# A change to a kernel

A Trainium2 kernel in raw Bass. Each change is traced through the code before it is run; then its result is given, and at the end why.

## The inputs

From the reference program:

~~~python
kernel_name = 'mk_flamingo_gated_d2_seqx_r2_f53e9f'
~~~

The reference program's inputs, by name, type and shape:

~~~text
x: float32 [8, 512, 512]
ctx_1024: float32 [8, 120, 512]
mask_BxS2_ik0: int32 [8, 120]
g_xattn: float32 [2]
g_ffn: float32 [2]
L0_xattn_W_q: float32 [512, 512]
L0_xattn_W_k: float32 [512, 512]
L0_xattn_W_v: float32 [512, 512]
L0_xattn_W_o: float32 [512, 512]
L0_ffn_Wc: float32 [512, 32, 4]
L0_ffn_bc: float32 [32, 4]
L0_ffn_W1: float32 [32, 4, 512, 32]
L0_ffn_b1: float32 [32, 4, 32]
L0_ffn_W2: float32 [32, 4, 512, 32]
L0_ffn_b2: float32 [32, 4, 512]
L1_xattn_Wq: float32 [512, 512]
L1_xattn_bq: float32 [512]
L1_xattn_Wk: float32 [512, 512]
L1_xattn_bk: float32 [512]
L1_xattn_Wv: float32 [512, 512]
L1_xattn_bv: float32 [512]
L1_xattn_Wo: float32 [512, 512]
L1_xattn_bo: float32 [512]
L1_ffn_W_r: float32 [512, 512]
L1_ffn_W_k: float32 [512, 512]
L1_ffn_W_v: float32 [512, 512]
L1_ffn_mu_r: float32 [512]
L1_ffn_mu_k: float32 [512]
~~~

## The kernel

This version passes the check below. Parts that the changes do not touch are left out, as marked.

~~~python
from contextlib import ExitStack
import concourse.bass as bass
import numpy as np
from concourse import mybir
ALU = mybir.AluOpType
ACT = mybir.ActivationFunctionType
AX = mybir.AxisListType
F32 = mybir.dt.float32
F32R = mybir.dt.float32r
I32 = mybir.dt.int32
P = 128
B, T, D = 8, 512, 512
S2 = 120
H, DK = 16, 32
C = D // P
NT = T // P
HJ = P // DK
ES, EF, G = 128, 32, 32
NG = B * T // G
GB = T // G
GT = P // G
NTILE = B * NT
EJ = P // EF
EK = ES // EJ
EPS = 1e-5
SCALE = 1.0 / float(np.sqrt(np.float32(DK)))
# ... lines 27 to 33 stand in the diff
class Steps:
    def __init__(self, eng, sem, base=0):
        self.eng, self.sem, self.base, self.n = eng, sem, base, 0
    def count(self, ins):
        ins.then_inc(self.sem, 1)
        self.n += 1
    def link(self, ins):
        self.count(ins)
        self.eng.wait_ge(self.sem, self.base + self.n)
def tools(nc, ctx):
    def sb(name, shape, dt=F32):
        return ctx.enter_context(nc.sbuf_tensor(name, shape, dt))
# ... lines 46 to 48 left out
    def sem(name):
        sems.append(nc.alloc_semaphore(name=name))
        return sems[-1]
# ... lines 52 to 56 left out
def three_passes(pe, out, lhs, rhs, ready=None):
    for c in range(C):
        if ready is not None:
            ready(c)
        (ah, al), (bh, bl) = lhs(c), rhs(c)
        pe.matmul(out, ah, bh, start=(c == 0), stop=False)
        pe.matmul(out, ah, bl, start=False, stop=False)
        last = pe.matmul(out, al, bh, start=False, stop=(c == C - 1))
    return last
def keys_and_values(nc, ctx_t, weights, biases, mask, kh_d, kl_d, km_d, v_d):
    N = B * S2
    HALF = N // 2
    with ExitStack() as ctx:
        sb, banks, sem = tools(nc, ctx)
# ... lines 71 to 75 left out
        kh, kl = sb("kv_kh", [P, 2, HALF], F32R), sb("kv_kl", [P, 2, HALF], F32R)
# ... lines 77 to 81 left out
        full, free = [sem(f"kv_full{i}") for i in range(2)], [sem(f"kv_free{i}") for i in range(2)]
# ... lines 83 to 88 left out
        bank = [ps["kv_p0"], ps["kv_p1"]]
        units = [(lay, kind, u) for lay in range(2) for kind in "kv" for u in range(8)]
        SPLITS = {4: 1, 8: 2, 16: 3}
        with nc.Block() as block:
            @block.sync
            def _(sp):
# ... lines 95 to 99 left out
                sp.dma_start(bv[:, :], biases[1].partition_broadcast(S2)).then_inc(bias_in, 16)
                sp.dma_start(mask_i[:, :], mask.rearrange("b s -> (b s)").partition_broadcast(P)).then_inc(mask_in, 16)
                nk = nv = 0
                for n, (lay, kind, u) in enumerate(units):
                    sp.wait_ge(free[n % 2], n // 2 + 1)
                    if kind == "k":
                        m, half = u // 2, u % 2
                        rows, cols = slice(m * P, (m + 1) * P), slice(half * HALF, (half + 1) * HALF)
                        sp.dma_start(kh_d[lay][rows, cols], f(kh[:, nk % 2, :])).then_inc(k_st[nk % 2], 16)
                        sp.dma_start(kl_d[lay][rows, cols], f(kl[:, nk % 2, :])).then_inc(k_st[nk % 2], 16)
                        if lay:
                            sp.wait_ge(km_done, u + 1)
                            sp.dma_start(km_d[rows, cols], f(km[:, u % 2, :])).then_inc(km_st[u % 2], 16)
                        nk += 1
                    else:
                        sp.dma_start(v_d[lay][u * S2:(u + 1) * S2, :], vo[:, nv % 2, :]).then_inc(v_st[nv % 2], 16)
# ... lines 116 to 131 left out
            def _(act):
                def high_parts(i):
                    act.wait_ge(w_in[i], 16)
                    for c in range(C):
                        act.activation(wh[:, i, c], raw[:, i, c], ACT.Copy).then_inc(hi_done, 1)
                high_parts(0)
                for c in range(C):
                    act.wait_ge(ctx_in[c], 16)
                    act.activation(ch[:, c], craw[:, c], ACT.Copy).then_inc(hi_done, 1)
# ... lines 141 to 157 left out
            def _(dve):
# ... lines 159 to 172 left out
                def stand_ins(u):
# ... lines 174 to 179 left out
                    for b in range(B // 2):
                        cols = slice(b * S2, (b + 1) * S2)
                        ins = dve.scalar_tensor_tensor(
                            out=km[:, k, cols], in0=dropped[:, half * HALF + b * S2:half * HALF + (b + 1) * S2],
                            scalar=mean[:, k, b:b + 1], in1=kept[:, k, cols], op0=ALU.mult, op1=ALU.add)
                    ins.then_inc(km_done, 1)
# ... lines 186 to 188 left out
                for n, (lay, kind, u) in enumerate(units):
# ... lines 190 to 195 left out
                    src = bank[n % 2]
# ... lines 197 to 219 left out
            def _(pe):
                for n, (lay, kind, u) in enumerate(units):
# ... lines 222 to 225 left out
                    if kind == "k":
                        m, half = u // 2, u % 2
                        cols = slice(half * HALF, (half + 1) * HALF)
# ... lines 229 to 233 left out
                    else:
                        cols = slice(u * S2, (u + 1) * S2)
# ... lines 236 to 239 left out
class Uses:
    def __init__(self, before, turn, last, after=(), first=None):
        self.before, self.turn, self.last, self.after = before, turn, last, after
        self.first = turn if first is None else first
    def n(self, i, kind, k):
        known = i is None or isinstance(i, int)
        names = {None: self.before, 0: self.first, B - 1: self.last, B: self.after}.get(i, self.turn) \
            if known else self.turn
        at = [x for x, name in enumerate(names) if name == kind][k]
        if i is None:
            return at
        at += len(self.before)
        if known and i == 0:
            return at
        if known and i == B:
            return at + len(self.first) + len(self.turn) * (B - 2) + len(self.last)
        return i * len(self.turn) + (at + len(self.first) - len(self.turn))
def attention(nc, lay, io):
    route, merge = lay == 0, lay == 1
    if route:
        TP = Uses(["ln1"] * 2, ["ln2"] * 2 + ["ln1"] * 2 + ["bc"] * 2 + ["chosen"] * 2,
                  ["ln2"] * 2 + ["bc"] * 2 + ["chosen"] * 2, ["ln2"] * 2 + ["chosen"] * 2, ["ln1"] * 2 + ["bc"] * 2)
        PJ = Uses(["q"] * 2, ["pv"] * 2 + ["q"] * 2 + ["o"] * 2, ["pv"] * 2 + ["o"] * 2)
        MT = Uses(["mt"], ["logits", "mt"], ["logits"], ["logits"], ["mt"])
    else:
        TP = Uses(["ln1"] * 2, ["ln1"] * 2 + ["bc"] * 2, ["bc"] * 2)
        PJ = Uses(["merge", "merge", "q", "q"], ["merge", "pv", "merge", "pv", "q", "q", "o", "o"],
                  ["pv", "pv", "o", "o"])
        MT = Uses(["mt"], ["mt"], [])
    SC = Uses(["max"] * 8, ["score"] * 8 + ["max"] * 8, ["score"] * 8)
# ... lines 270 to 274 left out
    with ExitStack() as ctx:
        sb, banks, sem = tools(nc, ctx)
        n_ = lambda s: f"a{lay}_{s}"
        wqh, wql = sb(n_("wqh"), [P, C, D], F32R), sb(n_("wql"), [P, C, D], F32R)
        woh, wol = sb(n_("woh"), [P, C, D], F32R), sb(n_("wol"), [P, C, D], F32R)
        ident, mhalf = sb(n_("ident"), [P, P]), sb(n_("mhalf"), [P, NT])
        gate = sb(n_("gate"), [P, 2])
        x2 = sb(n_("x2"), [P, 2, NT, D])
        xn = sb(n_("xn"), [P, NT, D])
        stats, mv = sb(n_("stats"), [P, NT, 6]), sb(n_("mv"), [P, NT, 2])
        mark = sb(n_("mark"), [P, NT + 1])
# ... lines 286 to 300 stand in the diff
        raw_q, raw_o = pvs[:, :, :], x2[:, 1]
        if route:
            wch, wcl = sb(n_("wch"), [P, C, ES], F32R), sb(n_("wcl"), [P, C, ES], F32R)
            bcol, tie = sb(n_("bcol"), [P, 1]), sb(n_("tie"), [P, G])
            lg, gmax = sb(n_("lg"), [P, T]), sb(n_("gmax"), [P, GB])
            perm = sb(n_("perm"), [P, T])
            chosen = sb(n_("chosen"), [P, 2, ES])
        else:
            bq = sb(n_("bq"), [P, C])
            mcol_i = sb(n_("mcol_i"), [S2, B], I32)
            bo, b2 = sb(n_("bo"), [P, D]), xn[:, 0, :]
            b2h, b2l = sb(n_("b2h"), [ES, D], F32R), sb(n_("b2l"), [ES, D], F32R)
            mall_i = xn[0:S2, 2:4].rearrange("p c t -> p (c t)")[:, 0:B * S2].bitcast(I32)
            mall_f = pr[:, :, :].rearrange("p h t -> p (h t)")[:, 0:B * S2]
            mall = sb(n_("mall"), [S2, B])
            kscale, kbias, kcur = sb(n_("kscale"), [S2, B]), sb(n_("kbias"), [S2, B]), sb(n_("kcur"), [S2, 2])
            rp = sb(n_("rp"), [ES, 2, RG, D])
            permb = sb(n_("permb"), [ES, T], F32R)
        ps = banks(*(n_(b) for b in ("sc0", "sc1", "tp0", "tp1", "pj0", "pj1", "sm", "x")))
        bank = {k: ps[n_(k)] for k in ("sc0", "sc1", "tp0", "tp1", "pj0", "pj1", "sm", "x")}
        full = {k: sem(n_("full_" + k)) for k in bank}
        free = {k: sem(n_("free_" + k)) for k in bank}
        x_in, x_st = ([sem(n_(f"{k}{t}")) for t in range(NT if merge else 1)] for k in ("x_in", "x_st"))
        k_in, kbd_in, v_in = sem(n_("k_in")), sem(n_("kbd_in")), sem(n_("v_in"))
        w_in = [sem(n_(f"w_in{i}")) for i in range(3)]
        c_in = sem(n_("c_in"))
        w_hi, w_lo, const = sem(n_("w_hi")), sem(n_("w_lo")), sem(n_("const"))
# ... lines 328 to 334 stand in the diff
            chosen_st = [sem(n_(f"chosen_st{i}")) for i in range(2)]
            permed, step = sem(n_("permed")), sem(n_("step"))
        else:
            kcur_done, bo_gated, bo_added = sem(n_("kcur_done")), sem(n_("bo_gated")), sem(n_("bo_added"))
# ... lines 339 to 342 left out
        first_turn = lambda i: isinstance(i, int) and i == 0
# ... lines 344 to 347 left out
        def turns(eng, turn, last=1):
# ... lines 349 to 356 left out
        with nc.Block() as block:
            @block.sync
            def _(sp):
                rows = lambda w: w.rearrange("(c p) n -> p c n", p=P)
                def load_x(j):
                    for t, x_in_ in enumerate(x_in):
                        ts = slice(t, t + 1) if merge else slice(0, NT)
                        sp.dma_start(x2[:, j % 2, ts], io["x"][j].rearrange("(t p) d -> p t d", p=P)[:, ts])\
# ... lines 365 to 373 stand in the diff
                    for a in range(HJ):
                        sp.dma_start(f(kbd[a * DK:(a + 1) * DK, :, a * S2:(a + 1) * S2]), src[a][:, :, cols])\
                          .then_inc(kbd_in, 16)
                def load_v(j):
                    sp.dma_start(v[:, :], io["v"][bass.ds(j * S2, S2), :]).then_inc(v_in, 16)
                def load_experts(j, t):
                    for a in range(2):
                        sp.dma_start(rp[:, a], io["rp"][bass.ds(j * GB + t * GT + a * RG, RG)].rearrange(
                            "n e d -> e n d")).then_inc(rp_in[a], 16)
                def load_spare(j, t):
                    sp.dma_start(spare[t], io["rp"][bass.ds(j * GB + t * GT, GT)].rearrange("n e d -> e n d"))\
# ... lines 385 to 400 stand in the diff
                if route:
                    load_x(0)
                sp.dma_start(gate[:, 0:1], io["gate"].partition_broadcast(P)).then_inc(c_in, 16)
                sp.dma_start(gate[:, 1:2], io["gate_before"].partition_broadcast(P)).then_inc(c_in, 16)
                if route:
                    sp.dma_start(bcol[:, :], io["bc"].rearrange("(p a) -> p a", a=1)).then_inc(c_in, 16)
                    sp.dma_start(tie[:, :], io["tie"].partition_broadcast(P)).then_inc(c_in, 16)
                    sp.dma_start(xn[:, 0, :].rearrange("p (c n) -> p c n", c=C), rows(io["wc"])).then_inc(w_in[2], 16)
# ... lines 409 to 412 left out
                else:
                    sp.dma_start(bq[:, :], io["bq"]).then_inc(c_in, 16)
                    sp.dma_start(bo[:, :], io["bo"].partition_broadcast(P)).then_inc(c_in, 16)
                    sp.dma_start(mcol_i[:, :], io["mask_t"]).then_inc(c_in, 16)
                    sp.dma_start(mall_i, io["mask"].rearrange("b s -> (b s)").partition_broadcast(S2))\
                      .then_inc(c_in, 16)
                    sp.dma_start(b2, io["b2"]).then_inc(c_in, 16)
# ... lines 420 to 422 left out
                    for t in range(1, NT):
                        sp.wait_ge(full[f"pj{(t - 1) % 2}"], PJ.n(None, "merge", (t - 1) // 2) + 1)
# ... lines 425 to 432 left out
                if merge:
                    load_x(1)
                    sp.wait_ge(full["pj1"], PJ.n(None, "merge", 1) + 1)
                    load_perm(1)
                    load_experts(1, 0)
                    for k in range(2):
# ... lines 439 to 446 stand in the diff
                      .then_inc(xn_st, 16)
                def store_perm(i):
                    sp.wait_ge(permed, i)
                    sp.dma_start(io["perm"][:, bass.ds((i - 1) * T, T)], perm[:, :]).then_inc(perm_st, 16)
                def store_chosen(i, ts):
                    for t in ts:
                        sp.wait_ge(free[f"tp{t % 2}"], TP.n(i, "chosen", t // 2) + 1)
                        sp.dma_start(io["chosen"][:, (i - 1) * NT + t], chosen[:, t % 2]).then_inc(chosen_st[t % 2], 16)
                def turn(i):
                    last, tail = last_turn(i), route and not first_turn(i)
# ... lines 457 to 459 left out
                            sp.wait_ge(xn2, NT * i)
                            sp.sem_inc(step, 1)
                            sp.wait_ge(x_st[0], 16 * i)
                        load_x(i + 1)
                    if tail:
                        store_normed(i)
                    if not last:
                        load_max_keys(i + 1)
                        if merge:
                            sp.wait_ge(full["pj0"], PJ.n(i, "merge", 0) + 1)
                            load_experts(i + 1, 2)
                    if tail:
                        store_perm(i)
                    if not last:
                        for k in range(2):
                            sp.wait_ge(full[f"sc{k}"], SC.n(i, "score", 7) + 1)
                        load_keys(i + 1)
                        if ahead:
                            sp.wait_ge(full["pj1"], PJ.n(i, "merge", 1) + 1)
                            load_perm(i + 2)
                            load_experts(i + 2, 0)
                        for k in range(2):
                            sp.wait_ge(full[f"pj{k}"], PJ.n(i, "pv", 1) + 1)
                        load_v(i + 1)
                        if ahead:
# ... lines 485 to 491 stand in the diff
                            load_spare(i + 2, 1)
# ... lines 493 to 500 stand in the diff
                            sp.wait_ge(free[f"pj{k}"], PJ.n(i, "o", 1) + 1)
                        sp.dma_start(io["x_out"][i].rearrange("(t p) d -> p t d", p=P), x2[:, i % 2])\
# ... lines 503 to 510 stand in the diff
                        if not last and not (isinstance(i, int) and i == B - 2):
                            for t in range(NT):
                                sp.wait_ge(x_st[t], 16 * (i + 1))
                                sp.dma_start(x2[:, i % 2, t], io["x"][i + 2].rearrange("(t p) d -> p t d", p=P)[:, t])\
# ... lines 515 to 528 left out
            def _(pool):
                steps = Steps(pool, fchain)
                steps.link(pool.memset(ident[:, :], 0.0))
                steps.link(pool.affine_select(out=ident[:, :], in_=ident[:, :], compare_op=ALU.not_equal, fill=1.0,
                                              base=0, pattern=[[-1, P]], channel_multiplier=1))
# ... lines 534 to 540 stand in the diff
                    pool.tensor_tensor(rstd[:, which, :], ve[:, which, :], mhalf[:, :], ALU.pow).then_inc(rstd_done, 1)
                power(0, 0)
                steps.link(pool.memset(pick[:, :, :], 0.0))
                for g in range(HJ):
                    steps.link(pool.memset(pick[:, g].rearrange("p (a b) -> p a b", b=HJ)[:, :, g:g + 1], 1.0))
                steps.link(pool.memset(part[:, :], -1.0))
                for j in range(HJ):
                    steps.link(pool.memset(part[j * DK:j * DK + C], 0.0))
                spread = ao[:, 0, :].rearrange("p (g c) -> p g c", g=C)
                steps.link(pool.memset(spread, 0.0))
                for g in range(C):
                    view = spread[:, g].rearrange("p (j i) -> p j i", i=DK)
                    for row in (g, C + g):
                        steps.link(pool.affine_select(out=view, in_=view, compare_op=ALU.not_equal, fill=1.0,
# ... lines 555 to 560 stand in the diff
                        pool.wait_ge(xn1, NT * j + t + 1)
                        pool.tensor_tensor(x2[:, j % 2, t], x2[:, j % 2, t], bo[:, :], ALU.add).then_inc(bo_added, 1)
                if merge:
                    pool.wait_ge(w_lo, 2 * C + 1)
                    pool.wait_ge(bo_gated, 1)
                    add_bias(0)
                def turn(i):
# ... lines 568 to 571 left out
                    if route and not first_turn(i):
# ... lines 573 to 577 left out
                    for g in range(C):
                        pool.wait_ge(a_hi, C * i + g + 1)
                        pool.tensor_tensor(atl[:, g], ao[:, g % AR], f(ath[:, g]), ALU.subtract).then_inc(a_lo, 1)
# ... lines 581 to 584 left out
            def _(act):
                act.wait_ge(c_in, 16 * (4 if route else 7))
                act.activation(gate[:, :], gate[:, :], ACT.Tanh).then_inc(w_hi, 1)
                if route:
                    act.wait_ge(w_in[2], 16)
                    act.activation(wch[:, :, :], xn[:, 0, :].rearrange("p (c n) -> p c n", c=C), ACT.Copy)\
                       .then_inc(w_hi, 1)
                else:
                    act.activation(b2h[:, :], b2, ACT.Copy).then_inc(w_hi, 1)
                for i, (hi, raw) in enumerate(((wqh, raw_q), (woh, raw_o))):
                    act.wait_ge(w_in[i], 16)
                    for c in range(C):
                        act.activation(hi[:, c], raw[:, c], ACT.Copy).then_inc(w_hi, 1)
                def transposed(i, which, chunks=range(C)):
                    for c in chunks:
                        kind = "ln1" if which == 1 else "ln2"
                        act.wait_ge(full[f"tp{c % 2}"], TP.n(i, kind, c // 2) + 1)
                        act.activation(xth[:, c], bank[f"tp{c % 2}"][:, :], ACT.Copy).then_inc(xt_hi, 1)
                def queries(i, j, ms):
                    for m in ms:
                        act.wait_ge(full[f"pj{m % 2}"], PJ.n(i, "q", m // 2) + 1)
                        act.activation(qh[:, m], bank[f"pj{m % 2}"][:, :], ACT.Identity,
# ... lines 607 to 613 stand in the diff
                act.wait_ge(w_lo, 2 * C + 1)
                def turn(i):
                    last = last_turn(i)
                    def exp(h):
                        act.wait_ge(full[f"sc{h % 2}"], SC.n(i, "score", h // 2) + 1)
                        if h >= RING:
                            g = (h - RING) // HJ
                            act.wait_ge(full[f"pj{g % 2}"], PJ.n(i, "pv", g // 2) + 1)
                        src = bank[f"sc{h % 2}"][0:S2, :]
                        if merge:
                            act.activation(pr[:, h % RING, :], src, ACT.Exp, scale=kcur[:, 0:1], bias=kcur[:, 1:2])\
                               .then_inc(free[f"sc{h % 2}"], 1)
                        else:
                            act.activation(pr[:, h % RING, :], src, ACT.Exp, scale=SCALE)\
                               .then_inc(free[f"sc{h % 2}"], 1)
                    def values(g):
                        act.wait_ge(full[f"pj{g % 2}"], PJ.n(i, "pv", g // 2) + 1)
                        act.activation(pvs[:, g], bank[f"pj{g % 2}"][:, :], ACT.Copy).then_inc(free[f"pj{g % 2}"], 1)
# ... lines 632 to 638 left out
                    if route and not first_turn(i):
# ... lines 640 to 650 left out
                    for g in range(C):
                        act.wait_ge(free[f"tp{g % 2}"], TP.n(i, "bc", g // 2) + 1)
                        act.activation(ath[:, g], ao[:, g % AR], ACT.Copy).then_inc(a_hi, 1)
# ... lines 654 to 661 left out
            def _(dve):
# ... lines 663 to 688 left out
                def norm(steps, x, which, count, done, stored=None, ins=None):
                    if ins is None:
                        ins = statistics(steps, x, 0)
                        for t in range(1, NT):
                            ins = dve.bn_stats(stats[:, t, :], x[:, t, :])
                    steps.link(ins)
                    steps.count(dve.memset(mark[:, NT:NT + 1], 0.0))
                    for t in range(NT):
                        ins = dve.bn_aggr(mv[:, t, :], stats[:, t, :])
                    steps.link(ins)
# ... lines 699 to 705 left out
                def merged(steps, i, j, t):
                    dve.wait_ge(x_in[t], 16 * (j + 1))
                    dve.wait_ge(full[f"pj{t % 2}"], PJ.n(i, "merge", t // 2) + 1)
                    xt = x2[:, j % 2, t]
                    dve.scalar_tensor_tensor(out=xt, in0=bank[f"pj{t % 2}"][:, :], scalar=gate[:, 1:2], in1=xt,
                                             op0=ALU.mult, op1=ALU.add).then_inc(free[f"pj{t % 2}"], 1)
                    dve.wait_ge(free[f"pj{t % 2}"], PJ.n(i, "merge", t // 2) + 1)
# ... lines 713 to 719 left out
                def queries(i, j, ms):
                    for m in ms:
                        dve.wait_ge(q_hi, C * j + m + 1)
                        src, dst = bank[f"pj{m % 2}"][:, :], ql[:, m]
                        if merge:
                            ins = dve.scalar_tensor_tensor(out=dst, in0=src, scalar=bq[:, m:m + 1], in1=f(qh[:, m]),
                                                           op0=ALU.add, op1=ALU.subtract)
                        else:
                            ins = dve.tensor_tensor(dst, src, f(qh[:, m]), ALU.subtract)
                        ins.then_inc(free[f"pj{m % 2}"], 1)
# ... lines 730 to 736 stand in the diff
                    dve.wait_ge(x_in[0], 16)
                ins = None
                for t in range(NT if merge else 0):
                    ins = merged(steps, None, 0, t)
                    if t == 2:
                        split_weight(0)
                norm(steps, x2[:, 0], 0, 0, xn1, ins=ins)
# ... lines 744 to 754 left out
                def normed_tail(steps, i):
                    for k in range(2):
                        dve.wait_ge(free[f"pj{k}"], PJ.n(i - 1, "o", 1) + 1)
                    norm(steps, x2[:, (i - 1) % 2], 1, norms_before(i, 2), xn2)
                    transposed(i, 2)
                def choose(steps, i):
                    dve.wait_ge(full["x"], MT.n(i, "logits", 0) + 1)
# ... lines 762 to 766 left out
                    dve.wait_ge(free["x"], MT.n(i, "logits", 0) + 1)
                    steps.link(dve.tensor_reduce(gmax[:, :], grouped(lg[:, :]), AX.X, ALU.max))
# ... lines 769 to 781 left out
                def turn(i):
# ... lines 783 to 786 left out
                    if not last:
# ... lines 788 to 790 left out
                        ins = [merged(steps, i, j, t) for t in range(NT)][-1] if merge else None
# ... lines 792 to 801 left out
                    for g in range(C):
# ... lines 803 to 805 left out
                        dve.wait_ge(free[f"pj{g % 2}"], PJ.n(i, "pv", g // 2) + 1)
# ... lines 807 to 812 left out
                    for t in range(NT):
# ... lines 814 to 818 left out
                        dve.wait_ge(full[f"pj{t % 2}"], PJ.n(i, "o", t // 2) + 1)
# ... lines 820 to 822 left out
                        dve.scalar_tensor_tensor(out=xt, in0=bank[f"pj{t % 2}"][:, :], scalar=gate[:, 0:1], in1=xt,
                                                 op0=ALU.mult, op1=ALU.add).then_inc(free[f"pj{t % 2}"], 1)
# ... lines 825 to 831 left out
            def _(pe):
                def transposes(i, which, chunks=range(C)):
# ... lines 834 to 838 left out
                    for c in chunks:
                        u = TP.n(i, kind, c // 2)
                        pe.wait_ge(free[f"tp{c % 2}"], u)
                        for t in range(NT):
                            last = pe.transpose(bank[f"tp{c % 2}"][:, t * P:(t + 1) * P], xn[:, t, c * P:(c + 1) * P],
                                                ident[:, :])
# ... lines 845 to 847 left out
                def queries(i, ms):
                    for m in ms:
                        pe.wait_ge(free[f"pj{m % 2}"], PJ.n(i, "q", m // 2))
                        cols = slice(m * P, (m + 1) * P)
                        three_passes(pe, bank[f"pj{m % 2}"][:, :],
                                     lambda c: (wqh[:, c, cols], wql[:, c, cols]),
                                     lambda c: (xth[:, c, :], xtl[:, c, :]),
                                     transposed(i, "ln1") if m == 0 else None).then_inc(full[f"pj{m % 2}"], 1)
                def max_tile(i, j, k):
                    m, t = k // NT, k % NT
                    pe.wait_ge(free[f"sc{k % 2}"], SC.n(i, "max", k // 2))
                    if t == 0:
                        pe.wait_ge(q_hi, C * j + m + 1)
                    out = bank[f"sc{k % 2}"][:, 0:HJ * S2]
                    pe.matmul(out, qh[:, m, t * P:(t + 1) * P], kbd[:, m, :], start=True, stop=True)\
                      .then_inc(full[f"sc{k % 2}"], 1)
# ... lines 864 to 872 stand in the diff
                    pe.wait_ge(free[f"pj{t % 2}"], PJ.n(i, "merge", t // 2))
                    out = bank[f"pj{t % 2}"]
                    cols = slice(t * P, (t + 1) * P)
                    pe.matmul(out[:, :], permb[:, cols], b2h[:, :], start=True, stop=False, skip_group_check=True)
                    pe.matmul(out[:, :], permb[:, cols], b2l[:, :], start=False, stop=False, skip_group_check=True)
# ... lines 878 to 889 left out
                    last.then_inc(full[f"pj{t % 2}"], 1)
# ... lines 891 to 899 left out
                pe.wait_ge(kbd_in, 16 * HJ)
# ... lines 901 to 906 left out
                def logits(i):
                    pe.wait_ge(free["x"], MT.n(i, "logits", 0))
# ... lines 909 to 911 left out
                def choices(i, ts):
                    for t in ts:
                        pe.wait_ge(permed, i)
                        pe.wait_ge(free[f"tp{t % 2}"], TP.n(i, "chosen", t // 2))
                        pe.transpose(bank[f"tp{t % 2}"][:, 0:ES], perm[:, t * P:(t + 1) * P], ident[:, :])\
                          .then_inc(full[f"tp{t % 2}"], 1)
# ... lines 918 to 926 stand in the diff
                            pe.wait_ge(free[f"sc{k}"], SC.n(i, "score", h // 2) + 1)
                        pe.wait_ge(free[f"pj{g % 2}"], PJ.n(i, "pv", g // 2))
                        if g == 0:
                            pe.wait_ge(free["sm"], SM.n(i, "sum", 0))
                        for a in range(HJ):
                            ins = pe.matmul(bank["sm"][a * DK:(a + 1) * DK, :], pick[:, g, :],
                                            pr[:, (HJ * g + a) % RING, :], start=(g == 0), stop=(g == C - 1),
                                            skip_group_check=True)
                        if g == C - 1:
                            ins.then_inc(full["sm"], 1)
                        for a in range(HJ):
                            h = HJ * g + a
                            ins = pe.matmul(bank[f"pj{g % 2}"][a * DK:(a + 1) * DK, :], v[:, h * DK:(h + 1) * DK],
                                            pr[:, h % RING, :], start=True, stop=True)
                        ins.then_inc(full[f"pj{g % 2}"], 1)
# ... lines 942 to 946 left out
                          .then_inc(full[f"tp{g % 2}"], 1)
                    merging = merge and not last_
                    def merge_(t):
# ... lines 950 to 979 stand in the diff
                        transposes(i, 1, EARLY)
                    values(3)
                    if not last_:
# ... lines 983 to 989 left out
                    if not last_:
                        pe.wait_ge(kbd_in, 16 * HJ * (i + 2))
                    for t in range(NT):
                        if tail:
                            choices(i, CHOSEN[t])
                        pe.wait_ge(free[f"pj{t % 2}"], PJ.n(i, "o", t // 2))
                        out, cols = bank[f"pj{t % 2}"][:, :], slice(t * P, (t + 1) * P)
                        maxes = MAXES[t]
                        for m in range(C):
                            if t == 0:
                                pe.wait_ge(a_lo, C * i + m + 1)
                            pe.matmul(out, ath[:, m, cols], woh[:, m, :], start=(m == 0), stop=False)
                            pe.matmul(out, ath[:, m, cols], wol[:, m, :], start=False, stop=False)
                            ins = pe.matmul(out, atl[:, m, cols], woh[:, m, :], start=False, stop=(m == C - 1))
                            if m == C - 1:
                                ins.then_inc(full[f"pj{t % 2}"], 1)
# ... lines 1006 to 1016 left out
def experts(nc, io):
# ... lines 1018 to 1020 left out
    with ExitStack() as outer:
        inner = outer.enter_context(nc.sbuf_tensor("e_inner", [P, EK, NG], F32))
        with ExitStack() as ctx:
# ... lines 1024 to 1045 left out
            with nc.Block() as block:
                @block.sync
                def _(sp):
# ... lines 1049 to 1062 left out
                    sp.dma_start(b1[:, :], io["b1"]).then_inc(b1_in, 16)
# ... lines 1064 to 1075 left out
                def _(act):
                    def turn(c, tiles):
                        for g in range(NG4):
                            act.wait_ge(full[f"e_g{g}"], GU * c)
                        for q in range(4):
                            act.wait_ge(raw_in[q % 2], 16 * (2 * c + q // 2 + 1))
                            act.activation(xh[:, q * XQ:(q + 1) * XQ], raw[:, q % 2], ACT.Copy).then_inc(x_hi, 1)
# ... lines 1083 to 1152 left out
                def _(pe):
                    with pe.Fori(0, C) as c:
# ... lines 1155 to 1169 left out
                        for w in range(WG):
                            k = w % NW
                            pe.wait_ge(free[f"e_h{k}"], WU * c + w // NW)
                            for b in range(4):
                                for a in range(EJ):
                                    e = (4 * w + b) * EJ + a
                                    ins = pe.matmul(bank[f"e_h{k}"][a * EF:(a + 1) * EF, b * NG:(b + 1) * NG],
                                                    w1[:, e, :], gt[:, e, :], start=True, stop=True,
                                                    skip_group_check=True)
                            ins.then_inc(full[f"e_h{k}"], 1)
        with ExitStack() as ctx:
# ... lines 1181 to 1191 left out
            with nc.Block() as block:
# ... lines 1193 to 1236 left out
                def _(dve):
                    dve.wait_ge(zero, 1)
                    def spread(u, s):
                        for a in range(EJ):
                            rows = slice(a * EF, (a + 1) * EF)
# ... lines 1242 to 1269 left out
def feed_forward(nc, io):
# ... lines 1271 to 1278 left out
    with ExitStack() as ctx:
        sb, banks, sem = tools(nc, ctx)
        wh, wl = sb("f_wh", [P, 3, C, D], F32R), sb("f_wl", [P, 3, C, D], F32R)
        ident, mhalf = sb("f_ident", [P, P]), sb("f_mhalf", [P, NT])
# ... lines 1283 to 1292 left out
        kh, kl = sb("f_kh", [P, C, T], F32R), sb("f_kl", [P, C, T], F32R)
        th, tmp = sb("f_th", [P, NT, D]), sb("f_tmp", [P, 2, D])
        names = [f"f_{a}{b}" for a in "tkrv" for b in range(2)]
        bank = banks(*names)
        full, free = {k: sem(k + "_full") for k in names}, {k: sem(k + "_free") for k in names}
# ... lines 1298 to 1305 left out
        with nc.Block() as block:
            @block.sync
            def _(sp):
                def load_x(j):
                    sp.dma_start(x4[:, j % 4], io["x"][j].rearrange("(t p) d -> p t d", p=P)).then_inc(x_in, 16)
                load_x(0)
                for i in range(2):
                    sp.dma_start(mu[:, i, :], io["mu"][i]).then_inc(c_in, 16)
                sp.dma_start(gate[:, :], io["gate"].partition_broadcast(P)).then_inc(c_in, 16)
                for i in range(3):
                    sp.dma_start(raws[i], io["w"][i].rearrange("(c p) n -> p c n", p=P)).then_inc(w_in[i], 16)
                sp.wait_ge(x_in, 16)
                load_x(1)
                def turn(i):
# ... lines 1320 to 1325 left out
                    sp.dma_start(io["out"][i].rearrange("(t p) d -> p t d", p=P), x4[:, i % 4]).then_inc(x_st, 16)
# ... lines 1327 to 1332 left out
            def _(pool):
                steps = Steps(pool, fchain)
                steps.link(pool.memset(ident[:, :], 0.0))
                pool.affine_select(out=ident[:, :], in_=ident[:, :], compare_op=ALU.not_equal, fill=1.0, base=0,
                                   pattern=[[-1, P]], channel_multiplier=1)
# ... lines 1338 to 1366 left out
            def _(act):
                def high_parts(i):
                    act.wait_ge(w_in[i], 16)
                    for c in range(C):
                        act.activation(wh[:, i, c], raws[i][:, c], ACT.Copy).then_inc(w_hi, 1)
# ... lines 1372 to 1375 left out
                def transposed(i):
                    for c, k in enumerate(TURN_BANK):
                        act.wait_ge(full[k], turned(i, c) + 1)
                        act.activation(xt[:, c, 1:T + 1], bank[k][:, :], ACT.Copy).then_inc(free[k], 1)
# ... lines 1380 to 1418 left out
            def _(dve):
# ... lines 1420 to 1427 left out
                def norm(steps, x, j):
                    steps.count(dve.memset(mark[:, :], 0.0))
                    for t in range(NT):
                        ins = dve.bn_stats(stats[:, t, :], x[:, t, :])
                    steps.link(ins)
                    steps.count(dve.memset(mark[:, :], 0.0))
                    for t in range(NT):
                        ins = dve.bn_aggr(mv[:, t, :], stats[:, t, :])
# ... lines 1436 to 1488 left out
            def _(pe):
# ... lines 1490 to 1500 left out
                def turn(i):
                    pe.wait_ge(mix_lo[0], C * (i + 1))
                    for m in range(C):
                        cols = slice(m * P, (m + 1) * P)
# ... lines 1505 to 1512 left out
                    for t in range(NT):
                        cols = slice(t * P, (t + 1) * P)
# ... lines 1515 to 1520 left out
                    for t in range(NT):
                        cols = slice(t * P, (t + 1) * P)
# ... lines 1523 to 1581 left out
~~~

## The check

Each version is built for the chip and then run in the instruction-level simulator with its race detector on. The run must end, and the outputs must be finite and agree with the reference within bounds. A version can fail by a data race, a semaphore race, a deadlock, NaN or inf, wrong values, a read of memory that it has not written, or a refusal by the build. The simulator fills memory that was never written with NaN and refuses most reads of bytes that still belong to an earlier tile.

## Change 1, to the kernel above

~~~diff
--- before.py
+++ after.py
@@ -27,7 +27,6 @@
 BIG = 1e30
 RG = 2
 RING = 8
-STACK = 3 * DK + 1
 def f(ap):
     return ap.bitcast(F32)
 LN_STEPS = 4
@@ -286,15 +285,15 @@
         ve, rstd = sb(n_("ve"), [P, 2, NT]), sb(n_("rstd"), [P, 2, NT])
         xth, xtl = sb(n_("xth"), [P, C, T], F32R), sb(n_("xtl"), [P, C, T], F32R)
         qh, ql = sb(n_("qh"), [P, C, T], F32R), sb(n_("ql"), [P, C, T], F32R)
-        qs = sb(n_("qs"), [STACK, H, T], F32R)
-        ks = sb(n_("ks"), [STACK, H, S2], F32R)
+        kh, kl = sb(n_("kh"), [P, C, S2], F32R), sb(n_("kl"), [P, C, S2], F32R)
+        mpick = sb(n_("mpick"), [P, C, S2], F32R)
         kbd = sb(n_("kbd"), [P, C, HJ * S2], F32R)
         v = sb(n_("v"), [S2, D])
         pick = sb(n_("pick"), [S2, HJ, DK])
         bc = sb(n_("bc"), [P, C, P], F32R)
         part = sb(n_("part"), [P, 1])
         pr = sb(n_("pr"), [S2, RING, T])
-        mx, mt = sb(n_("mx"), [P, NT, H]), sb(n_("mt"), [H, T], F32R)
+        mx, mt = sb(n_("mx"), [P, NT, HJ, DK]), sb(n_("mt"), [P, T], F32R)
         rs, rx = sb(n_("rs"), [P, T]), sb(n_("rx"), [P, T], F32R)
         pvs, ao = sb(n_("pvs"), [P, C, T]), sb(n_("ao"), [P, AR, T])
         ath, atl = sb(n_("ath"), [P, C, T], F32R), sb(n_("atl"), [P, C, T], F32R)
@@ -328,7 +327,6 @@
         ve_done, rstd_done = sem(n_("ve_done")), sem(n_("rstd_done"))
         xn1, xn2 = sem(n_("xn1")), sem(n_("xn2"))
         xt_hi, q_hi, a_hi, a_lo = sem(n_("xt_hi")), sem(n_("q_hi")), sem(n_("a_hi")), sem(n_("a_lo"))
-        q_stacked, m_stacked = sem(n_("q_stacked")), sem(n_("m_stacked"))
         dchain, fchain = sem(n_("dchain")), sem(n_("fchain"))
         if route:
             xn_st, perm_st = sem(n_("xn_st")), sem(n_("perm_st"))
@@ -365,9 +363,8 @@
                           .then_inc(x_in_, 16)
                 def load_keys(j):
                     cols = bass.ds(j * S2, S2)
-                    for r, k in enumerate((io["kh"], io["kl"], io["kh"])):
-                        sp.dma_start(f(ks[r * DK:(r + 1) * DK]), k.rearrange("(h p) s -> p h s", p=DK)[:, :, cols])\
-                          .then_inc(k_in, 16)
+                    for k, src in ((kh, io["kh"]), (kl, io["kl"])):
+                        sp.dma_start(f(k[:, :, :]), rows(src)[:, :, cols]).then_inc(k_in, 16)
                 def load_max_keys(j):
                     cols = bass.ds(j * S2, S2)
                     src = io["kmax"].rearrange("(c j p) s -> j p c s", p=DK, j=HJ)
@@ -385,16 +382,6 @@
                       .then_inc(spare_in[t], 16)
                 def load_perm(j):
                     sp.dma_start(f(permb[:, :]), io["perm"][:, bass.ds(j * T, T)]).then_inc(permb_in, 16)
-                def stack_queries(i, j):
-                    for k in range(2):
-                        sp.wait_ge(free[f"pj{k}"], PJ.n(i, "q", 1) + 1)
-                    for r, q in enumerate((qh, qh, ql)):
-                        for a in range(HJ):
-                            sp.dma_start(f(qs[r * DK:(r + 1) * DK]).rearrange("p (c a) t -> p c a t", a=HJ)[:, :, a],
-                                         f(q[a * DK:(a + 1) * DK])).then_inc(q_stacked, 16)
-                def stack_max(i):
-                    sp.wait_ge(free["x"], MT.n(i, "mt", 0) + 1)
-                    sp.dma_start(f(qs[3 * DK:STACK]).rearrange("a h t -> a (h t)"), f(mt[:, :])).then_inc(m_stacked, 16)
                 def load_weight(i):
                     w, raw = ((io["wq"], raw_q), (io["wo"], raw_o))[i]
                     sp.dma_start(raw, rows(w)).then_inc(w_in[i], 16)
@@ -439,8 +426,6 @@
                         sp.wait_ge(full[f"tp{k}"], TP.n(None, "ln1", 1) + 1)
                     load_spare(1, 3)
                     load_spare(1, 1)
-                stack_queries(None, 0)
-                stack_max(None)
                 def store_normed(i):
                     sp.wait_ge(xn2, NT * i)
                     sp.dma_start(io["xn_out"][i - 1].rearrange("(t p) d -> p t d", p=P), xn[:, :, :])\
@@ -485,7 +470,6 @@
                             for k in range(2):
                                 sp.wait_ge(full[f"tp{k}"], TP.n(i, "ln1", 1) + 1)
                             load_spare(i + 2, 3)
-                        stack_queries(i, i + 1)
                         if ahead:
                             for k in range(2):
                                 sp.wait_ge(free[f"tp{k}"], TP.n(i, "bc", 1) + 1)
@@ -493,8 +477,6 @@
                     if tail:
                         store_chosen(i, (0, 1))
                     if route:
-                        if not last:
-                            stack_max(i)
                         if tail:
                             store_chosen(i, (2, 3))
                         for k in range(2):
@@ -503,8 +485,6 @@
                           .then_inc(x_st[0], 16)
                     else:
                         for t in range(NT):
-                            if t == NT - 1 and not last:
-                                stack_max(i)
                             sp.wait_ge(free[f"pj{t % 2}"], PJ.n(i, "o", t // 2) + 1)
                             sp.dma_start(io["x_out"][i].rearrange("(t p) d -> p t d", p=P)[:, t], x2[:, i % 2, t])\
                               .then_inc(x_st[t], 16)
@@ -534,7 +514,7 @@
                 steps.link(pool.memset(mhalf[:, :], -0.5))
                 pool.drain().then_inc(const, 1)
                 steps.link(pool.memset(f(kbd[:, :, :]), 0.0))
-                steps.link(pool.memset(f(ks[3 * DK:STACK]), 1.0))
+                steps.link(pool.memset(mx[:, :, :, :], 0.0))
                 pool.drain().then_inc(const, 1)
                 def power(which, count):
                     pool.wait_ge(ve_done, count + 1)
@@ -555,6 +535,14 @@
                                                       base=-row, pattern=[[-DK, HJ], [0, DK]],
                                                       channel_multiplier=1))
                 steps.link(pool.tensor_copy(bc[:, :, :], spread))
+                picks = ao[:, 1, 0:C * S2].rearrange("p (c s) -> p c s", c=C)
+                steps.link(pool.memset(picks, 0.0))
+                for c in range(C):
+                    for j in range(HJ):
+                        steps.link(pool.affine_select(out=picks[:, c], in_=picks[:, c], compare_op=ALU.not_equal,
+                                                      fill=1.0, base=-(DK * j + c), pattern=[[0, S2]],
+                                                      channel_multiplier=1))
+                steps.link(pool.tensor_copy(mpick[:, :, :], picks))
                 pool.drain().then_inc(const, 1)
                 def add_bias(j):
                     for t in range(NT):
@@ -607,7 +595,7 @@
                                        bias=bq[:, m:m + 1] if merge else 0.0).then_inc(q_hi, 1)
                 def negated_max(i):
                     act.wait_ge(full["x"], MT.n(i, "mt", 0) + 1)
-                    act.activation(mt[:, :], bank["x"][0:H, :], ACT.Copy, scale=-1.0).then_inc(free["x"], 1)
+                    act.activation(mt[:, :], bank["x"][:, :], ACT.Copy, scale=-1.0).then_inc(free["x"], 1)
                 transposed(None, 1)
                 queries(None, 0, range(C))
                 negated_max(None)
@@ -730,7 +718,7 @@
                 def maxima(i, k):
                     m, t = k // NT, k % NT
                     dve.wait_ge(full[f"sc{k % 2}"], SC.n(i, "max", k // 2) + 1)
-                    dve.tensor_reduce(mx[:, t, m * HJ:(m + 1) * HJ],
+                    dve.tensor_reduce(mx[:, t, :, m],
                                       bank[f"sc{k % 2}"][:, 0:HJ * S2].rearrange("p (a s) -> p a s", a=HJ), AX.X,
                                       ALU.max).then_inc(free[f"sc{k % 2}"], 1)
                 if route:
@@ -864,9 +852,11 @@
                 def max_rows(i):
                     for k in range(2):
                         pe.wait_ge(free[f"sc{k}"], SC.n(i, "max", 7) + 1)
+                        pe.wait_ge(free[f"pj{k}"], PJ.n(i, "q", 1) + 1)
                     pe.wait_ge(free["x"], MT.n(i, "mt", 0))
                     for t in range(NT):
-                        last = pe.transpose(bank["x"][0:H, t * P:(t + 1) * P], mx[:, t, :], ident[:, :])
+                        last = pe.transpose(bank["x"][:, t * P:(t + 1) * P], mx[:, t].rearrange("p a m -> p (a m)"),
+                                            ident[:, :])
                     last.then_inc(full["x"], 1)
                 def merge_tile(i, j, t):
                     pe.wait_ge(permb_in, 16 * (j + 1))
@@ -918,9 +908,17 @@
                 def turn(i):
                     last_, tail = last_turn(i), route and not first_turn(i)
                     def score(h):
-                        pe.wait_ge(free[f"sc{h % 2}"], SC.n(i, "score", h // 2))
-                        pe.matmul(bank[f"sc{h % 2}"][0:S2, :], ks[:, h, :], qs[:, h, :], start=True, stop=True)\
-                          .then_inc(full[f"sc{h % 2}"], 1)
+                        m = h // HJ
+                        for k in range(2):
+                            pe.wait_ge(free[f"sc{k}"], SC.n(i, "score", h // 2))
+                        for n, (lhs, rhs) in enumerate(((kh[:, m], qh[:, m]), (kh[:, m], ql[:, m]),
+                                                        (kl[:, m], qh[:, m]), (mpick[:, m], mt[:, :]))):
+                            for k in range(2):
+                                at = slice((h % HJ + k) * DK, (h % HJ + k + 1) * DK)
+                                ins = pe.matmul(bank[f"sc{k}"][0:S2, :], lhs[at], rhs[at], start=(n == 0),
+                                                stop=(n == 3))
+                                if n == 3:
+                                    ins.then_inc(full[f"sc{k}"], 1)
                     def values(g):
                         h = HJ * g + HJ - 1
                         for k in range(2):
@@ -950,30 +948,25 @@
                         if merging:
                             merge_tile(i, i + 1, t)
                     merge_(0)
-                    pe.wait_ge(k_in, 48 * (i + 1))
-                    pe.wait_ge(q_stacked, 16 * 3 * HJ * (i + 1))
-                    pe.wait_ge(m_stacked, 16 * (i + 1))
-                    for h in range(2):
-                        score(h)
+                    pe.wait_ge(k_in, 32 * (i + 1))
+                    pe.wait_ge(free["x"], MT.n(None if first_turn(i) else i - 1, "mt", 0) + 1)
+                    score(0)
                     merge_(1)
-                    for h in range(2, 6):
+                    for h in range(2, 6, 2):
                         score(h)
                     pe.wait_ge(v_in, 16 * (i + 1))
                     values(0)
-                    for h in range(6, 8):
-                        score(h)
+                    score(6)
                     merge_(2)
-                    for h in range(8, 10):
-                        score(h)
+                    score(8)
                     if tail:
                         transposes(i, 2)
                     values(1)
-                    for h in range(10, 12):
-                        score(h)
+                    score(10)
                     merge_(3)
                     if tail:
                         logits(i)
-                    for h in range(12, 16):
+                    for h in range(12, 16, 2):
                         score(h)
                     values(2)
                     if not last_ and EARLY:
~~~

### Trace

1. Hunks in order.
 - `STACK` goes.
 - `qs`, `ks` go; `kh`, `kl`, `mpick` [P,4,120] arrive; `mx` becomes [P,4,4,32], `mt` [P,512].
 - Semaphores `q_stacked`, `m_stacked` go.
 - `load_keys`: two DMAs instead of three on `k_in`.
 - `stack_queries`, `stack_max` and all their calls (prologue, turn, store loop) go from SP.
 - Pool: memset of `mx` replaces the ones row; `mpick` is built in `ao[:, 1]`.
 - ACT `negated_max` covers 128 rows of bank `x`; DVE `maxima` writes `mx[:, t, :, m]`.
 - PE: `max_rows` gains a wait on `free[pj]` and a full transpose; `score(h)` does a head pair in four passes; the turn waits on `k_in` 32(i+1) and `free["x"]`.

2. Space. `qs` gave back 16*512*4 = 32768 B and `ks` 7680 B; `kh`, `kl`, `mpick` take 5760 B and `mx` grows by 1792 B. The total falls.

3. Does the selected row hold the right maximum? Head h = 4m+j. `mx[:, t, :, m]` places band a at column 32a+m, so after the transpose row 32j+m of `mt` is head h. `picks[:, c]` is filled where partition = 32j+c. Band j of `mpick[:, m]` selects exactly row 32j+m. The columns of `mx` that hold no head are zero, so all is finite. The key layout `(c p)` puts head h at chunk h//4, band h%4, the same as `qh`. The values are right.

4. Matmul legality. Operands start at 0, 32, 64 or 96 with 32 rows, on both sides alike. The Trainium skill's PSUM page warns about TensorE writes from different row tiles into one bank. Within `score(0)`, band 0 goes only to sc0 and band 1 only to sc1; `score(2)` (bands 2, 3) first waits for both `free["sc*"]` at 1, after the exps of heads 0 and 1. Each bank sees one row tile at a time. `start=(n == 0)` opens one group per bank.

5. Counts. `full["sc0"]` and `full["sc1"]` still rise once per head. `score(14)` waits for exp 12 and 13, which need pv group (12-8)//4 = 1, issued by `values(1)` earlier. No cycle. `k_in`: 32(i+1) equals two DMAs per turn. `free["x"]` in route: turn 0 waits 1; turn 1 waits n(0)+1 = 2; turn 2 waits n(1)+1 = 4 (mt, mt, logits, mt). Merge, last turn i=7: n(6)+1 = 8, the eighth mt. These agree.

6. Is `mpick` ready before `score(0)`? It is covered by the third `const` increment. `pick` is covered by the same increment and is read in `values(0)`, and no printed line between the turn's start and `values(0)` waits on `const`. The PE wait therefore has to be earlier, in left-out prologue lines. Likewise, `mx` is zeroed before the second `const` increment, together with `kbd`, whose DMA has to follow that. The size of `AR` is left out; `ao[:, 1]` needs it to be at least 2.

7. Are `qh`, `ql`, `mt` overwritten while scores read them? `PJ` places "q" after both "pv" uses, and ACT waits on `full["pj*"]` of q. The TensorE page says matmuls complete in program order, so the scores are finished. `ql` is ready because `max_rows` now waits on `free["pj*"]` for q, and `max_rows` feeds the `free["x"]` wait of the next score. This holds.

8. Which waits went with the removed SP blocks? `stack_queries` held `free["pj0/1"]` ≥ q+1. `stack_max` held `free["x"]` ≥ mt+1. The latter implied that `negated_max` had run, hence `max_rows`, hence all 16 `max_tile` matmuls that read `kbd`. What follows on SP? In `turn(i)`: `if not last: load_max_keys(i + 1)`, which writes `f(kbd[a * DK:(a + 1) * DK, :, ...])`. `load_max_keys` itself has no wait.

9. Merge layer, by hand for turn 0. SP's prologue ends with waits on `full["tp0/1"]` of the prologue's ln1, then `load_spare(1, 3)` and `load_spare(1, 1)`. Formerly `stack_max(None)` came next; now `turn(0)` does. Of lines 457 to 459, indentation requires two `if` headers (the `xn2` wait sits two levels below the turn's body and `load_x(i + 1)` one level below), and `ahead`, used later, needs its definition: three lines, leaving no room for a wait. The nested waits serve `load_x(i + 1)`, which merge does its own way in its prologue and store loop; `store_normed` is route only. Then `load_max_keys(1)` is issued.

10. Where is PE then? `full["tp*"]` of ln1 is raised by the transposes. Only afterwards come `queries(None, ...)`, with three passes over four chunks, and then the prologue's `max_tile` calls, whose `kbd[:, m, :]` is the old turn-0 data. `pe.wait_ge(kbd_in, 16 * HJ)` orders these after the first load, but nothing printed orders the second load after these reads. The DMA for batch 1 writes `kbd` while batch 0's matmuls read it.

11. Route layer, turn 0. `load_x(1)` writes `x2[:, 1]`, which is `raw_o`, the source of `woh` and `wol`; then `load_max_keys(1)` follows. The printed guard before both was `stack_max(None)` together with `stack_queries(None, 0)`. Lines 409 to 412 and 425 to 432 are left out, so another guard on `raw_o` cannot be excluded. For `kbd` such a guard would have to wait for the whole maximum pass inside the loading prologue.

12. Later route turns: `store_normed(i)` waits on `xn2` ≥ 4i, which DVE reaches after its maxima of turn i-1, so the steady route case appears covered. Turn 0 has `tail` false and lacks this. In merge's steady turns only `free["pj*"]` of the o tiles precedes the reload; whether max tiles follow the last o tile is in left-out lines.

13. Weighing. Arithmetic, layout, counts and slots close. The open fault is the lost `free["x"]` wait ahead of `load_max_keys(1)` in turn 0: a DMA write of `kbd` (and in route probably of `x2[:, 1]`) unordered with engine reads. The detector should report it before any value is compared. The remaining doubt is a guard in unseen lines. The expectation is a data race.

Verdict before the run: it fails with a data race (chance of passing: 17 in 100).

### Result

The version failed with a data race.

~~~text
RaceCondition: Single-core race (core 0)
WRITE(a0_kbd) without proper synchronization with prior op WRITE(a0_kbd) that updates a0_kbd_in to 16, but this WRITE only waited on a0_kbd_in >= 0 since its last clear or decrement (128 increments before that are not counted). Both are SDMA packets (numbered per (queue, engine) ring, over the whole run, in the order their producers registered them): prior is packets on HWDGE queue of SP (qSPDynamicHW) engines 0,1,2,3,4,5,6,7,8,9,10,11,12,13,14,15 (#78 on engine 0); current is packets on HWDGE queue of SP (qSPDynamicHW) engines 0,1,2,3,4,5,6,7,8,9,10,11,12,13,14,15 (#83 on engine 0): same ring [cut]
Prior Instruction I-994 :  SP DMACopy wait:S[a0_const]>=2 out=[dt.float32@a0_kbd_set:[[1920, 32], [480, 4], [1, 120]]] in=[dt.float32@s_kh0_set:[[960, 32], [122880, 4], [1, 120]]] queue=qSPDynamicHW mode=Copy oob_is_err=True cce_op=AluOpType.bypass single_packet=False ant_dge_precooked=True  update:S[a0_kbd_in]+=16
Current Instruction I-1000 :  SP DMACopy out=[dt.float32@a0_kbd_set:[[1920, 32], [480, 4], [1, 120]]] in=[dt.float32@s_kh0_set+120:[[960, 32], [122880, 4], [1, 120]]] queue=qSPDynamicHW mode=Copy oob_is_err=True cce_op=AluOpType.bypass single_packet=False ant_dge_precooked=True  update:S[a0_kbd_in]+=16
~~~

## Trying a fix

Steps 8, 10 and 11 found it: I-994 writes `a0_kbd` for batch 0, I-1000 (offset 120) for batch 1, having waited on `a0_kbd_in` >= 0. The line is cut after "same ring". SP needs the `free["x"]` waits of `stack_max` back, likewise in both layers' later turns.

~~~diff
--- before.py
+++ after.py
@@ -427,4 +427,5 @@
                     load_spare(1, 3)
                     load_spare(1, 1)
+                sp.wait_ge(free["x"], MT.n(None, "mt", 0) + 1)
                 def store_normed(i):
                     sp.wait_ge(xn2, NT * i)
@@ -478,4 +479,6 @@
                         store_chosen(i, (0, 1))
                     if route:
+                        if not last:
+                            sp.wait_ge(free["x"], MT.n(i, "mt", 0) + 1)
                         if tail:
                             store_chosen(i, (2, 3))
@@ -486,4 +489,6 @@
                     else:
                         for t in range(NT):
+                            if t == NT - 1 and not last:
+                                sp.wait_ge(free["x"], MT.n(i, "mt", 0) + 1)
                             sp.wait_ge(free[f"pj{t % 2}"], PJ.n(i, "o", t // 2) + 1)
                             sp.dma_start(io["x_out"][i].rearrange("(t p) d -> p t d", p=P)[:, t], x2[:, i % 2, t])\
~~~

`free["x"]` rises after `negated_max`, which follows `max_rows` and every maximum matmul on `kbd`; those followed the first load through `kbd_in`. The new load is thus ordered after the old write and reads. Counts and places are those of the removed `stack_max`, so a deadlock is unlikely. What remains is a fault hidden behind the first: a missing `const` wait for `mpick`, the size of `AR`, or a race in left-out lines. Chance of passing: 80 in 100.

The patched version passed the check.

The run confirms that the three waits together clear the check; the patched version was not run on a chip. The prologue wait cures the fault and keeps the change. It also holds back route's `load_x(1)`. The later waits hold back `x_out` stores, and no run tested any of the three waits alone. "SP needs the `free["x"]` waits ... likewise in both layers' later turns" is unproven for route, where `store_normed(i)` appears to cover the reload; both rest on left-out lines.

## Why change 1 failed

The rule, which rests on the Trainium skill's DMA page: a later DMA over bytes that an earlier SP DMA writes needs a wait, direct or through another engine, that proves the earlier one landed. One queue or ring gives no such order between two writes.

Before the change, `stack_max(None)` stood ahead of `turn(0)`, and its wait proved indirectly that all four loads had landed and been read.

On a chip. The hazard is there too: the loads may mix, batch 1's keys may replace batch 0's before the matmuls read them, and the second load's increments can fill the 64 PE awaits. How far outputs would move is not run; `kbd` feeds only the subtracted maximum.

The trace in hindsight. The forecast of the trace was right, and steps 8 to 11 decided it. The message pairs two DMA writes in the route layer; step 13 expected "unordered with engine reads", the other half of the same missing order.

Step 13's "in route probably of `x2[:, 1]`" is not borne out: the message names only `kbd`, although `load_x(1)` comes before `load_max_keys(1)` in turn 0; the patched version waits before `load_x(1)` as well, so its pass alone does not tell whether left-out lines guard `raw_o`.

Step 12's "after its maxima of turn i-1" and its merge doubt rest on left-out lines. The patched version's pass settles for the checker step 6's `const` wait and size of `AR`.

Step 4's "at 1" is a wrong number: `SC` puts eight maxima first, so in turn 0 `score(2)` waits for `SC.n(0, "score", 1)` = 9 on both `free["sc*"]`. Its conclusion, after the exps of heads 0 and 1, holds. In step 9, `stack_queries(None, 0)` came before `stack_max(None)`; this changes nothing in the argument.

To carry over. When a change removes DMAs from a queue, list the waits that went with them and ask which later, unguarded DMA on that queue reloads a buffer, such as `kbd`, relying on them for the earlier load's landing, for its readers, or for both.
